# A change to a kernel

A Trainium2 kernel in raw Bass. Each change is traced through the code before it is run; then its result is given, and at the end why.

## The inputs

From the reference program:

~~~python
kernel_name = 'mk_flamingo_gated_d2_seqx_r8_8a2b3d'
~~~

The reference program's inputs, by name, type and shape:

~~~text
x: float32 [16, 64, 256]
ctx_1024: float32 [16, 64, 128]
mask_BxS2_bf1: bool [16, 64]
g_xattn: float32 [2]
g_ffn: float32 [2]
L0_xattn_Wq: float32 [256, 256]
L0_xattn_bq: float32 [256]
L0_xattn_Wk: float32 [128, 256]
L0_xattn_bk: float32 [256]
L0_xattn_Wv: float32 [128, 256]
L0_xattn_bv: float32 [256]
L0_xattn_Wkv_dca: float32 [128, 512]
L0_xattn_bkv_dca: float32 [512]
L0_xattn_qn_w: float32 [16]
L0_xattn_qn_b: float32 [16]
L0_xattn_kn_w: float32 [16]
L0_xattn_kn_b: float32 [16]
L0_xattn_kn_dca_w: float32 [16]
L0_xattn_kn_dca_b: float32 [16]
L0_xattn_Wo: float32 [256, 256]
L0_xattn_bo: float32 [256]
L0_ffn_gate_w: float32 [16, 256]
L0_ffn_Wg: float32 [16, 256, 64]
L0_ffn_Wu: float32 [16, 256, 64]
L0_ffn_Wd: float32 [16, 64, 256]
L0_ffn_sWg: float32 [256, 64]
L0_ffn_sWu: float32 [256, 64]
L0_ffn_sWd: float32 [64, 256]
L0_ffn_shared_gate_w: float32 [256, 1]
L1_xattn_Wq: float32 [256, 2048]
L1_xattn_Wk: float32 [128, 1024]
L1_xattn_Wv: float32 [128, 1024]
L1_xattn_Wo: float32 [2048, 256]
L1_ffn_lut: float32 [16]
L1_ffn_gate_idx: int32 [688, 256]
L1_ffn_up_idx: int32 [688, 256]
L1_ffn_down_idx: int32 [256, 688]
~~~

## The kernel

This version passes the check below. Parts that the changes do not touch are left out, as marked.

~~~python
from contextlib import ExitStack
import numpy as np
import concourse.bass as bass
from concourse import mybir
ALU = mybir.AluOpType
ACT = mybir.ActivationFunctionType
F32 = mybir.dt.float32
F32R = mybir.dt.float32r
BF16 = mybir.dt.bfloat16
I32 = mybir.dt.int32
U32 = mybir.dt.uint32
U8 = mybir.dt.uint8
AX = mybir.AxisListType.X
P = 128
B, S, D = 16, 64, 256
DV = 128
GROUPS = 4
TG = B * S // GROUPS
BG = TG // S
TILES = TG // P
DC = D // P
H0, HD0 = 16, 16
DCA = 16
MAIN = S - DCA
PARTS = ((0, MAIN), (MAIN, S))
# ... lines 26 to 30 left out
HALF = H1 // 2
PAIRS1 = HALF // 2
HG = H1 // GROUPS
INTER, LUT = 688, 16
FC = -(-INTER // P)
# ... lines 36 to 44 left out
NWA = 2 * DC * D + 4 * D
# ... lines 46 to 53 left out
        self.sem, self.per_group, self.n, self.base = sem, per_group, 0, 0
# ... lines 55 to 57 left out
    def up(self):
        self.n += 1
        return self.sem, 1
    def at(self, g, n):
        return self.sem, g * self.per_group + (n + self.base)
    def last(self, g):
        return self.at(g, self.n)
def build(nc, a):
    ctx = ExitStack()
    with ctx:
        def sb(name, shape, dt=F32):
            return ctx.enter_context(nc.sbuf_tensor(name, shape, dt))[:]
        def sem(name):
            return ctx.enter_context(nc.semaphore(name))
        def signals(phase, **per_group):
            return {k: Signal(sem(f"{phase}_{k}"), n) for k, n in per_group.items()}
        ps = ctx.enter_context(nc.psum_tensor("ps", [P, 8, 512], F32))[:]
# ... lines 75 to 78 left out
        ident, parity = const[:, 0:P], const[:, P:P + 2]
# ... lines 80 to 95 left out
        xT_hi = sb("xT_hi", [P, DC, TG], F32R)
        xT_lo = sb("xT_lo", [P, DC, TG], F32R)
        shared_r = sb("shared_r", [P, 2 * NWA], F32R)
        wB_hi = sb("wB_hi", [P, GROUPS * GB], F32R)
        wB_lo = sb("wB_lo", [P, GROUPS * GB], F32R)
        wS_hi = sb("wS_hi", [P, NWS], F32R)
# ... lines 102 to 108 stand in the diff
        wN_hi = sb("wN_hi", [P, H1, D], F32R)
        wN_lo = sb("wN_lo", [P, H1, D], F32R)
        work = sb("work", [P, 7800])
        workr = sb("workr", [P, 8 * TG + NSEL], F32R)
# ... lines 113 to 119 left out
        def split_tokens(v):
            return v.rearrange("p c n -> p (c n)")
        def bc_last(v, n):
            return v.unsqueeze(2).broadcast_to([v.shape[0], v.shape[1], n])
# ... lines 124 to 149 left out
        fg_hi, fu_hi, fd_hi = wF(wB_hi)
        fg_lo, fu_lo, fd_lo = wF(wB_lo)
        waited = sem("waited")
        const_in, gates_in, x0_in, x_in, ctxT_in, vec_in, lut_in, mask_in = (
            sem(n) for n in ("const_in", "gates_in", "x0_in", "x_in", "ctxT_in", "vec_in", "lut_in", "mask_in"))
        wA1_in, wA2_in, wS_in, sel_in, setup_pool, setup_act, setup_dve, out_done = (
            sem(n) for n in ("wA1_in", "wA2_in", "wS_in", "sel_in", "setup_pool", "setup_act", "setup_dve", "out_done"))
        ident_ready, mask_cleared = sem("ident_ready"), sem("mask_cleared")
# ... lines 158 to 168 stand in the diff
                     combT_done=1, combT_hi=1, combT_lo=1, gu_done=CH, tanh_ready=CH, h1=CH, h2=CH, bc_done=CH,
                     h3=CH, h_hi=CH, h_lo=CH, out_done=1, x_done=TILES, join_done=4, join_hi=4, join_lo=4)
        B_prep_in = sem("B_prep_in")
        C = signals("C", mask_ready=2, ctx_masked=TILES, cx_hi=1, cx_lo=1, q_done=2 * PAIRS1, q_ready=2 * PAIRS1,
                    scores_done=4, maxed=4, shifted=4, exp_ready=4, summed=4, recip_ready=4, probs_ready=4,
# ... lines 174 to 176 left out
        Dp = signals("D", gu_done=FC, tanh_ready=FC, h1=FC, h3=FC, h_hi=FC, h_lo=FC, out_done=1,
                     x_done=TILES)
        free_at_start = [s.start_at(n) for s, n in ((A["x_done"], 1), (Bp["x_done"], 1), (C["x_done"], 1),
                                                    (Dp["x_done"], 1), (Bp["join_lo"], 1), (Bp["h2"], 3), (Dp["h3"], 3))]
        def front_stats(dve, f, g):
            for t in range(TILES):
                nc.vector.bn_stats(stats[:, t, :], x[:, g * TILES + t, :]).then_inc(*front["stat"].up())
            for t in range(TILES):
                dve.wait_ge(*front["stat"].at(f, t + 1))
                dve.sem_inc(waited, 1)
                nc.vector.bn_aggr(mv[:, t, :], stats[:, t, :]).then_inc(*front["stat"].up())
            dve.wait_ge(*front["stat"].at(f, 4))
            nc.vector.tensor_scalar(ve, mv[:, :, 1], 1e-5, None, ALU.add).then_inc(*front["var_ready"].up())
# ... lines 190 to 197 left out
        def front_pool(pool, f):
            pool.wait_ge(*front["var_ready"].at(f, 1))
            nc.gpsimd.tensor_tensor(rstd, ve, expo, ALU.pow).then_inc(*front["rstd_ready"].up())
        def turn(src, to):
            for c in range(DC):
                for t in range(TILES):
                    last = nc.tensor.transpose(ps[:, to, c * TG + t * P:c * TG + (t + 1) * P],
                                               src[:, t, c * P:(c + 1) * P], ident)
            return last
# ... lines 207 to 218 stand in the diff
            pe.wait_ge(*front["lo_ready"].at(f, 1))
        def after(g):
            return (g + 1) % GROUPS
        def mm3(out, l_hi, l_lo, r_hi, r_lo, start, stop, loose=False):
            for i, (l, r) in enumerate(((l_hi, r_hi), (l_hi, r_lo), (l_lo, r_hi))):
                last = nc.tensor.matmul(out, l, r, start=start and i == 0, stop=stop and i == 2)
            return last
        take = carver(workA)
# ... lines 227 to 230 left out
        probs = take(TILES * 1024).rearrange("p (t k n) -> p t k n", t=TILES, n=S)
# ... lines 232 to 235 left out
        cols = take(NCOL)
        q_scale, q_shift = take(2), take(2)
        vnext = take(TILES * D).rearrange("p (t n) -> p t n", t=TILES)
        kx = take(DC * BG * PAIRS0 * S).rearrange("p (k a n) -> p k a n", a=PAIRS0, n=S)
# ... lines 240 to 249 stand in the diff
            pe.wait_ge(*A["ctx_hi"].at(n, 2))
            pe.wait_ge(*A["ctx_lo"].at(n, 2))
# ... lines 252 to 270 left out
        def pe_A_scores(pe, n, t):
            pe.wait_ge(*A["kT_ready"].at(n, 2 * PAIRS0))
            pe.wait_ge(*A["qx_ready"].at(n, 2))
            for c in range(DC):
                o = ps[:, 2 * t + c, :].rearrange("p (a b n) -> p a b n", a=PAIRS0, b=2)
# ... lines 276 to 283 stand in the diff
        def act_A_square(act, n):
            act.wait_ge(*A["kv_ready"].at(n, 4))
# ... lines 286 to 292 left out
        def act_A_qk(act, n):
            act.wait_ge(*A["qT_done"].at(n, 1))
            for h in range(2):
                nc.scalar.activation(qx[:, :, h, :], ps[:, 4, :].rearrange("p (k n) -> p k n", n=S), ACT.Identity,
                                     scale=q_scale[:, h:h + 1], bias=q_shift[:, h:h + 1]
# ... lines 298 to 374 left out
        def pe_A_out(pe, g):
            pe.wait_ge(*A["an_hi"].at(g, 1))
            pe.wait_ge(*A["an_lo"].at(g, 1))
            for t in range(TILES):
                for c in range(DC):
                    last = mm3(ps[:, 7, t * D:(t + 1) * D], aT_hi[:, c, t * P:(t + 1) * P],
# ... lines 381 to 389 stand in the diff
                           ).then_inc(*A["pT_ready"].up())
        def act_A_an(act, g):
            act.wait_ge(*A["pv_done"].at(g, 1))
            for b in range(2):
                for h in range(2):
                    src = ps[S * h:S * h + S, 6:8, :].rearrange("p t (k b h n) -> p (t k) b h n", b=2, h=2, n=HD0)
                    dst = an[S * b:S * b + S].rearrange("p t (k h n) -> p (t k) h n", k=8, h=2)
                    nc.scalar.copy(dst[:, :, h, :], src[:, :, b, h, :]).then_inc(*A["an_ready"].up())
        def act_A_upper(act, g):
            act.wait_ge(*A["anT_done"].at(g, 1))
            nc.scalar.copy(split_tokens(aT_hi), ps[:, 6, :]).then_inc(*A["an_hi"].up())
# ... lines 401 to 417 stand in the diff
                nc.vector.tensor_reduce(smA[:, t, 16 * i:16 * i + 16], probs[:, t, :, lo:hi], AX,
                                        ALU.add).then_inc(*A["summed"].up())
            dve.wait_ge(*A["summed"].at(g, 2 * t + 2))
            nc.vector.reciprocal(rcA[:, t, :], smA[:, t, :]).then_inc(*A["recip_ready"].up())
# ... lines 422 to 444 left out
        def pe_A_start(pe):
# ... lines 446 to 448 left out
            front_pe(pe, 1, 7)
            pe_A_turn(pe, 0)
# ... lines 451 to 460 stand in the diff
            pe_A_values(pe, g, 0)
            if more:
# ... lines 463 to 475 left out
            if more:
                pe_A_scores(pe, n, 1)
        def act_A_start(act):
            act_A_ctx(act, 0)
# ... lines 480 to 485 stand in the diff
            act_A_k(act, 0)
            act.wait_ge(wS_in, 16)
            nc.scalar.copy(wS_hi, stage[:, GB:GB + NWS]).then_inc(setup_act, 1)
            act.wait_ge(sel_in, 16)
            act.wait_ge(padded, 3)
            nc.scalar.copy(sel[0:E + 1].rearrange("p k n -> p (k n)"), stage[0:E + 1, 0:NSEL]).then_inc(setup_act, 1)
        def act_A(act, g, more, two_more):
# ... lines 493 to 508 stand in the diff
            if more:
                front_upper(act, g + 2, 1)
            act_A_an(act, g)
            act_A_upper(act, g)
        def dve_A_start(dve):
# ... lines 514 to 559 left out
            nc.vector.tensor_tensor(wS_lo, stage[:, GB:GB + NWS], wS_hi.bitcast(F32),
# ... lines 561 to 574 stand in the diff
            dve_A_sum(dve, g, 1)
            if more:
# ... lines 577 to 601 left out
        take = carver(work)
# ... lines 603 to 609 left out
        th, h1, h2, h3 = ([take(TG) for _ in range(3)] for _ in range(4))
        take_r = carver(workr)
        h_hi, h_lo = ([take_r(TG) for _ in range(3)] for _ in range(2))
# ... lines 613 to 620 left out
        JOIN = ((wM_hi, wM_lo), (wM_hi, wM_lo), (wN_hi, wN_lo), (wN_hi, wN_lo))
        def rows_B(k):
            return P if k < EC else F
        def gate_of(k):
            return ps[:, (3, 4, 1)[k % 3], 0:TG]
        def up_of(k):
            return ps[:, (3, 4, 1)[k % 3], TG:2 * TG]
# ... lines 628 to 638 left out
            def gate_up(k):
                pe.wait_ge(*Bp["h2"].at(g, k - 2))
                if k < EC:
                    col = slice(k % 2 * P, k % 2 * P + P)
                    for o, w_hi, w_lo in ((gate_of(k), eg_hi, eg_lo), (up_of(k), eu_hi, eu_lo)):
                        for c in range(DC):
                            last = mm3(o, w_hi[:, k // 2, c, col],
                                       w_lo[:, k // 2, c, col], xT_hi[:, c, :], xT_lo[:, c, :], c == 0, c == DC - 1)
                else:
                    for c in range(DC):
                        last = mm3(gate_of(k), sgu_hi[:, c, :], sgu_lo[:, c, :], xT_hi[:, c, :],
                                   xT_lo[:, c, :], c == 0, c == DC - 1)
                last.then_inc(*Bp["gu_done"].up())
# ... lines 652 to 657 left out
            def down(k):
                pe.wait_ge(*Bp["h_hi"].at(g, k + 1))
                pe.wait_ge(*Bp["h_lo"].at(g, k + 1))
                n = rows_B(k)
                d_hi, d_lo = (ed_hi[:, k // 2, k % 2, :], ed_lo[:, k // 2, k % 2, :]) if k < EC else (sd_hi, sd_lo)
                for t in range(TILES):
                    last = mm3(ps[:, 6 + t, 0:D], h_hi[k % 3][0:n, t * P:(t + 1) * P],
                               h_lo[k % 3][0:n, t * P:(t + 1) * P], d_hi, d_lo, k == 0, k == EC)
                return last
# ... lines 667 to 715 left out
            def tanh(k):
                act.wait_ge(*Bp["gu_done"].at(g, k + 1))
                n = rows_B(k)
                nc.scalar.activation(th[k % 3][0:n], gate_of(k)[0:n], ACT.Tanh,
                                     scale=0.5).then_inc(*Bp["tanh_ready"].up())
            def upper(k):
                act.wait_ge(*Bp["h3"].at(g, k + 1))
                n = rows_B(k)
                nc.scalar.copy(h_hi[k % 3][0:n], h3[k % 3][0:n]).then_inc(*Bp["h_hi"].up())
# ... lines 725 to 838 left out
        take = carver(work)
# ... lines 840 to 844 left out
        take_r = carver(workr)
        pT_hi, pT_lo = (take_r(TILES * 512).rearrange("p (t n) -> p t n", t=TILES) for _ in range(2))
        cx_hi, cx_lo = (take_r(TILES * DV).rearrange("p (t n) -> p t n", t=TILES) for _ in range(2))
        ident_r = take_r(P)
        neg_max = take_r(4 * 8).rearrange("p (s n) -> p s n", s=4)
        z_hi, z_lo = (shared_r[:, i * HALF * TG:(i + 1) * HALF * TG].rearrange("p (h n) -> p h n", h=HALF)
                      for i in range(2))
        idx = stage[:, 0:sum(ROUNDS)].bitcast(I32)
        TURNED = ((5, 0), (0, 5))
# ... lines 854 to 861 stand in the diff
                return w[r][:, :, bass.ds(g * IG, IG)]
            return w[2][:, :, bass.ds(g * DG, DG)]
        def shape_r(v, r):
            return v.rearrange("p (c n) -> p c n", c=DC if r < 2 else FC)
# ... lines 866 to 879 left out
        def pe_C(pe, g, more):
# ... lines 881 to 911 left out
            def mix(u, t):
                n = u * BG + 2 * t
                if u == 0 and t == 0:
                    pe.wait_ge(*C["cx_lo"].at(g, 1))
                    pe.wait_ge(*C["q_ready"].at(g, 2 * PAIRS1))
                if t == 0:
                    pe.wait_ge(*C["pT_lo"].at(g, 2 * u + 2))
# ... lines 919 to 931 stand in the diff
                    pe.wait_ge(*C["z_lo"].at(g, u * BG + 2 * t + 2))
                    if t == 0:
                        pe.wait_ge(*C["x_done"].at(g, u))
# ... lines 935 to 941 left out
            every, first, second = range(HALF), range(HALF // 2), range(HALF // 2, HALF)
# ... lines 943 to 960 left out
            output(0, 1, first)
            turn_probs(1, 0)
            turn_probs(1, 1)
            front_pe(pe, 9 + g, 3)
# ... lines 965 to 974 stand in the diff
            act.wait_ge(*C["q_done"].at(g, n + 1))
            nc.scalar.copy(qt[:, n % PAIRS1].rearrange("p b h n -> p h b n"),
                           q_of(n).rearrange("p (h b n) -> p h b n", h=2, b=BG)
# ... lines 978 to 985 left out
        def act_C(act, g, more):
            def exps(u, s):
# ... lines 988 to 990 left out
                nc.scalar.activation(split_tokens(pC[:, s]), ps[:, 3 + s, :], ACT.Exp,
                                     scale=HD1 ** -0.5).then_inc(*C["exp_ready"].up())
            def upper_probs(u):
                for s in range(2):
                    act.wait_ge(*C["pT_done"].at(g, 2 * u + s + 1))
                    dst = pT_hi.rearrange("p t (j n) -> p t j n", j=PAIRS1)[:, :, 2 * s:2 * s + 2, :]
                    nc.scalar.copy(dst.rearrange("p t j n -> p j t n"),
                                   ps[:, TURNED[u][s], :].rearrange("p (j t n) -> p j t n", j=2, t=2)
                                   ).then_inc(*C["pT_hi"].up())
            def upper_z(u, k):
                act.wait_ge(*C["z_done"].at(g, u * BG + k + 1))
# ... lines 1002 to 1008 stand in the diff
                for j in steps:
                    nc.scalar.activation(lev[:, j, 0:n], bits[:, 0, 0:n], ACT.Identity, scale=lut_step[:, j:j + 1],
                                         bias=lut[:, 2 * j:2 * j + 1]).then_inc(*C["level1"].up())
            def upper_decoded(r):
                act.wait_ge(*C["chosen"].at(g, 3 * r + 3))
                nc.scalar.copy(decoded((fg_hi, fu_hi, fd_hi), g, r), shape_r(lev[:, 0, 0:ROUNDS[r]], r)
                               ).then_inc(*C["dec_hi"].up())
# ... lines 1016 to 1029 left out
            upper_decoded(0)
            exps(1, 0)
            level1(1, (5, 6))
            exps(1, 1)
# ... lines 1034 to 1056 stand in the diff
                                    ).then_inc(*C["mask_ready"].up())
            nc.vector.tensor_copy(ctx_g, ctx_T[:, bass.ds(g * TG, TG)]).then_inc(*C["mask_ready"].up())
# ... lines 1059 to 1065 left out
        def dve_C(dve, g, more):
            def top(u, s):
# ... lines 1068 to 1070 left out
                nc.vector.tensor_reduce(neg_max[:, n, :], sc, AX, ALU.max, negate=True).then_inc(*C["maxed"].up())
            def sums(u, s):
                n = 2 * u + s
                dve.wait_ge(*C["exp_ready"].at(g, n + 1))
                nc.vector.tensor_reduce(smC[:, n, :], pC[:, s], AX, ALU.add).then_inc(*C["summed"].up())
                dve.wait_ge(*C["summed"].at(g, n + 1))
                nc.vector.reciprocal(rcC[:, n, :], smC[:, n, :]).then_inc(*C["recip_ready"].up())
            def lower_probs(u):
                for s in range(2):
                    dve.wait_ge(*C["pT_hi"].at(g, 2 * u + s + 1))
                    lo, hi = (v.rearrange("p t (j n) -> p t j n", j=PAIRS1)[:, :, 2 * s:2 * s + 2, :]
                              .rearrange("p t j n -> p j t n") for v in (pT_lo, pT_hi))
                    nc.vector.tensor_tensor(lo, ps[:, TURNED[u][s], :].rearrange("p (j t n) -> p j t n", j=2, t=2),
                                            hi.bitcast(F32), ALU.subtract).then_inc(*C["pT_lo"].up())
# ... lines 1085 to 1091 stand in the diff
                dve.wait_ge(*C["out_done"].at(g, u + 1))
                if u:
                    dve.wait_ge(*C["x_done"].at(g, 1))
                xg = x[:, bass.ds(g * TILES, TILES), :]
                nc.vector.scalar_tensor_tensor(out=xg, in0=ps[:, 2, :].rearrange("p (t n) -> p t n", t=TILES),
                                               scalar=tg[:, 2:3], in1=xg, op0=ALU.mult,
                                               op1=ALU.add).then_inc(*C["x_done"].up())
            def take_bits(r, which):
                n, o = ROUNDS[r], sum(ROUNDS[:r])
                if r == 0 and which[0] == 0:
                    dve.wait_ge(C_idx_in, g * 16 + 16)
                elif which[0] == 0:
                    dve.wait_ge(*C["level1"].at(g, 8 * r))
                    dve.wait_ge(*C["chosen"].at(g, 3 * r))
                for bit in which:
                    nc.vector.tensor_scalar(bits[:, bit, 0:n], idx[:, o:o + n], 1 << bit, None,
                                            ALU.bitwise_and).then_inc(*C["bits"].up())
            def choose(r, steps):
                n = ROUNDS[r]
                dve.wait_ge(*C["level1"].at(g, 8 * r + 8))
                for i in steps:
                    step = 1 << i
                    left, right = (lev[:, k::2 * step, 0:n] for k in (0, step))
                    m = bits[:, i + 1:i + 2, 0:n].broadcast_to([P, 4 // step, n])
                    if i:
                        dve.wait_ge(*C["chosen"].at(g, 3 * r + i))
                    else:
                        dve.wait_ge(*C["bits"].at(g, 4 * r + 4))
                    dve.sem_inc(waited, 1)
                    nc.vector.copy_predicated(left, m, right).then_inc(*C["chosen"].up())
            every = (0, 1, 2, 3)
            top(0, 0)
            take_bits(0, every)
            top(0, 1)
            sums(0, 0)
# ... lines 1127 to 1132 stand in the diff
            choose(0, (2,))
            take_bits(1, (0,))
# ... lines 1135 to 1161 stand in the diff
                    n = 2 * u + s
                    pool.wait_ge(*C["recip_ready"].at(g, n + 1))
                    nc.gpsimd.tensor_tensor(pC[:, s], pC[:, s], bc_last(rcC[:, n, :], S),
                                            ALU.mult).then_inc(*C["probs_ready"].up())
            def level1(r, steps):
                n = ROUNDS[r]
                pool.wait_ge(*C["bits"].at(g, 4 * r + 1))
                if r and steps[0] == 0:
                    pool.wait_ge(*C["dec_lo"].at(g, r))
                pool.sem_inc(waited, 1)
                for j in steps:
                    nc.gpsimd.tensor_scalar(lev[:, j, 0:n], bits[:, 0, 0:n], lut_step[:, j:j + 1],
                                            lut[:, 2 * j:2 * j + 1], ALU.mult, ALU.add).then_inc(*C["level1"].up())
# ... lines 1175 to 1208 left out
        take = carver(work)
        fth, fh1, fh3 = ([take(TG) for _ in range(3)] for _ in range(3))
        take_r = carver(workr)
# ... lines 1212 to 1290 stand in the diff
                                        ALU.subtract).then_inc(*Dp["h_lo"].up())
        def sp_D(sp, g):
            sp.wait_ge(*Dp["x_done"].at(g, TILES))
# ... lines 1294 to 1297 left out
        def _(sp):
# ... lines 1299 to 1331 left out
        def _(pe):
# ... lines 1333 to 1344 left out
            pe.wait_ge(*Bp["x_done"].at(GROUPS, 0))
            pe.wait_ge(ident_ready, 1)
            pe_C_start(pe)
            with pe.Fori(0, GROUPS - 1) as g:
# ... lines 1349 to 1358 stand in the diff
            nc.scalar.copy(wA_hi[:, 0:NWC], stage[:, 0:NWC]).then_inc(wA_hi_ready, 1)
            act.wait_ge(wA2_in, 16)
            nc.scalar.copy(wA_hi[:, NWC:], stage[:, NWC:NWA]).then_inc(wA_hi_ready, 1)
# ... lines 1362 to 1375 left out
            act.wait_ge(*Bp["x_done"].at(GROUPS, 0))
            nc.scalar.copy(ident_r, ident).then_inc(ident_ready, 1)
            act_C_start(act)
# ... lines 1379 to 1388 stand in the diff
                dve.sem_inc(signal, n)
            dve_A_start(dve)
            with dve.Fori(0, GROUPS - 2) as g:
# ... lines 1392 to 1401 left out
            front_stats(dve, 9, 1)
            dve_C_context(dve, 0)
# ... lines 1404 to 1412 stand in the diff
            nc.gpsimd.memset(workAr[:, 0:4 * TG].bitcast(F32), 0.0).then_inc(setup_pool, 1)
            nc.gpsimd.memset(kx.rearrange("p k a n -> p (k a n)"), 0.0).then_inc(setup_pool, 1)
# ... lines 1415 to 1425 left out
            with pool.Fori(0, GROUPS) as g:
                pool_B(pool, g)
            pool.wait_ge(setup_dve, 6)
            pool.wait_ge(*Bp["x_done"].at(GROUPS, 0))
# ... lines 1430 to 1440 stand in the diff
    f = {}
    f["x"] = i["x"].reshape(GROUPS * TILES, P, D)
    c = i["ctx_1024"].reshape(B * S, DV)
# ... lines 1444 to 1473 left out
    up = [i[n].T.reshape(DC, P, GROUPS, IG).transpose(2, 1, 0, 3).reshape(GROUPS, P, -1)
          for n in ("L1_ffn_gate_idx", "L1_ffn_up_idx")]
# ... lines 1476 to 1506 left out
~~~

## The check

Each version is built for the chip and then run in the instruction-level simulator with its race detector on. The run must end, and the outputs must be finite and agree with the reference within bounds. A version can fail by a data race, a semaphore race, a deadlock, NaN or inf, wrong values, a read of memory that it has not written, or a refusal by the build. The simulator fills memory that was never written with NaN and refuses most reads of bytes that still belong to an earlier tile.

## Change 1, to the kernel above

~~~diff
--- before.py
+++ after.py
@@ -102,7 +102,7 @@
         wS_lo = sb("wS_lo", [P, NWS], F32R)
         stage = sb("stage", [P, GCW])
         with nc.sbuf_tensor("workA", [P, 13248], F32) as early, \
-                nc.sbuf_tensor("workAr", [P, 4 * TG + 2 * DC * TG], F32R) as early_r:
+                nc.sbuf_tensor("workAr", [P, 4 * TG + 2 * DC * TG + TILES * 32 + P], F32R) as early_r:
             workA, workAr = early[:], early_r[:]
         wM_hi = sb("wM_hi", [P, H1, D], F32R)
         wM_lo = sb("wM_lo", [P, H1, D], F32R)
@@ -158,11 +158,12 @@
         front = signals("front", stat=4, var_ready=1, rstd_ready=1, xn_ready=2, xT_done=1, hi_ready=1, lo_ready=1)
         A = signals("A", dve=4, act=1, ctx_hi=2, ctx_lo=2, kv_done=2, q_done=1, kv_ready=6, q_ready=1,
                     squared=1, grp_var=1, grp_guess=1, scaled=1, qT_done=2, kT_ready=2 * PAIRS0,
-                    qx_ready=2, scores_done=2, maxed=4, shifted=4, exp_ready=2, summed=4, recip_ready=2,
+                    qx_ready=2, scores_done=2, maxed=4, shifted=2, exp_ready=2, summed=4, recip_ready=2,
                     probs_ready=4, pT_done=2, pT_ready=2, pv_done=1, an_ready=4, anT_done=1, an_hi=1, an_lo=1,
                     o_done=1, o_biased=1, x_done=1, prep_hi=1, prep_lo=1)
         centred, wA_hi_ready, wA_lo_ready = sem("centred"), sem("wA_hi_ready"), sem("wA_lo_ready")
         A_prep_in = sem("A_prep_in")
+        ident_A_ready = sem("ident_A_ready")
         padded = sem("padded")
         CH = EC + 1
         Bp = signals("B", dve=12, logits_done=1, shifted=1, exp_ready=1, gate_ready=1, comb_ready=2,
@@ -207,12 +208,12 @@
         def front_pe(pe, f, to):
             pe.wait_ge(*front["xn_ready"].at(f, TILES))
             turn(xn, to).then_inc(*front["xT_done"].up())
-        def front_upper(act, f, to):
+        def front_upper(act, f, to, hi=xT_hi):
             act.wait_ge(*front["xT_done"].at(f, 1))
-            nc.scalar.copy(split_tokens(xT_hi), ps[:, to, :]).then_inc(*front["hi_ready"].up())
-        def front_lower(dve, f, to):
+            nc.scalar.copy(split_tokens(hi), ps[:, to, :]).then_inc(*front["hi_ready"].up())
+        def front_lower(dve, f, to, hi=xT_hi, lo=xT_lo):
             dve.wait_ge(*front["hi_ready"].at(f, 1))
-            nc.vector.tensor_tensor(split_tokens(xT_lo), ps[:, to, :], split_tokens(xT_hi).bitcast(F32),
+            nc.vector.tensor_tensor(split_tokens(lo), ps[:, to, :], split_tokens(hi).bitcast(F32),
                                     ALU.subtract).then_inc(*front["lo_ready"].up())
         def x_split(pe, f):
             pe.wait_ge(*front["hi_ready"].at(f, 1))
@@ -240,10 +241,12 @@
         qx = take(2 * DC * TG).rearrange("p (k h n) -> p k h n", h=2, n=S)
         an = take(TILES * D).rearrange("p (t n) -> p t n", t=TILES)
         gsum, gssq, gvar, gln, guess, gsq, gfix, grs = (take(64) for _ in range(8))
-        mxA, smA, rcA = (take(64).rearrange("p (t n) -> p t n", t=TILES) for _ in range(3))
+        smA, rcA = (take(64).rearrange("p (t n) -> p t n", t=TILES) for _ in range(2))
         take_r = carver(workAr)
         ctxm = [take_r(TG).rearrange("p (b n) -> p b n", b=BG) for _ in range(4)]
         aT_hi, aT_lo = (take_r(DC * TG).rearrange("p (c n) -> p c n", c=DC) for _ in range(2))
+        neg_maxA = take_r(TILES * 32).rearrange("p (t n) -> p t n", t=TILES)
+        ident_A = take_r(P)
         def ctx_rows(g, lo, hi):
             return ctx_T[:, bass.ds(g * TG, TG)].rearrange("p (b n) -> p b n", b=BG)[:, :, lo:hi]
         def pe_A_kv(pe, n):
@@ -276,8 +279,18 @@
                 for b in range(2):
                     k = c * BG + 2 * t + b
                     last = nc.tensor.matmul(o[:, :, b, :], qx[:, k].rearrange("p h n -> p (h n)"),
-                                            kx[:, k], start=True, stop=True)
+                                            kx[:, k], start=b == 0, stop=False,
+                                            skip_group_check=True)
             last.then_inc(*A["scores_done"].up())
+        def pe_A_shift(pe, g, t):
+            pe.wait_ge(*A["maxed"].at(g, 2 * t + 2))
+            for c in range(2):
+                o = ps[:, 2 * t + c, :].rearrange("p (k n) -> p k n", n=S)
+                for i, (lo, hi) in enumerate(PARTS):
+                    first = 16 * i + 8 * c
+                    last = nc.tensor.matmul(o[:, :, lo:hi], ident_A, bc_last(neg_maxA[:, t, first:first + 8], hi - lo),
+                                            start=False, stop=True, skip_group_check=True)
+            last.then_inc(*A["shifted"].up())
         def act_A_ctx(act, n):
             for i, (lo, hi) in enumerate(PARTS):
                 nc.scalar.copy(ctxm[2 * i][:, :, lo:hi], ctx_rows(n, lo, hi)).then_inc(*A["ctx_hi"].up())
@@ -381,9 +394,9 @@
                                aT_lo[:, c, t * P:(t + 1) * P], wo_hi[:, c, :], wo_lo[:, c, :], c == 0, c == DC - 1)
             last.then_inc(*A["o_done"].up())
         def act_A_exp(act, g, t):
-            act.wait_ge(*A["shifted"].at(g, 2 * t + 2))
-            v = split_tokens(probs[:, t])
-            nc.scalar.activation(v, v, ACT.Exp, scale=HD0 ** -0.5).then_inc(*A["exp_ready"].up())
+            act.wait_ge(*A["shifted"].at(g, t + 1))
+            nc.scalar.activation(split_tokens(probs[:, t]), split_tokens(ps[:, 2 * t:2 * t + 2, :]), ACT.Exp,
+                                 scale=HD0 ** -0.5).then_inc(*A["exp_ready"].up())
         def act_A_probs(act, g, t):
             act.wait_ge(*A["pT_done"].at(g, t + 1))
             nc.scalar.copy(split_tokens(pT[:, t]), split_tokens(ps[:, 2 * t:2 * t + 2, :])
@@ -401,17 +414,12 @@
         def act_A_prep(act, g):
             act.wait_ge(A_prep_in, g * 16 + 16)
             nc.scalar.copy(wB_hi[:, bass.ds(g * GB, GB)], stage[:, 0:GB]).then_inc(*A["prep_hi"].up())
-        def dve_A_shift(dve, g, t):
+        def dve_A_top(dve, g, t):
             dve.wait_ge(*A["scores_done"].at(g, t + 1))
             s = split_tokens(ps[:, 2 * t:2 * t + 2, :]).rearrange("p (k n) -> p k n", n=S)
             for i, (lo, hi) in enumerate(PARTS):
-                nc.vector.tensor_reduce(mxA[:, t, 16 * i:16 * i + 16], s[:, :, lo:hi], AX,
-                                        ALU.max).then_inc(*A["maxed"].up())
-            for i, (lo, hi) in enumerate(PARTS):
-                dve.wait_ge(*A["maxed"].at(g, 2 * t + i + 1))
-                nc.vector.tensor_tensor(probs[:, t, :, lo:hi], s[:, :, lo:hi],
-                                        bc_last(mxA[:, t, 16 * i:16 * i + 16], hi - lo),
-                                        ALU.subtract).then_inc(*A["shifted"].up())
+                nc.vector.tensor_reduce(neg_maxA[:, t, 16 * i:16 * i + 16], s[:, :, lo:hi], AX,
+                                        ALU.max, negate=True).then_inc(*A["maxed"].up())
         def dve_A_sum(dve, g, t):
             dve.wait_ge(*A["exp_ready"].at(g, t + 1))
             for i, (lo, hi) in enumerate(PARTS):
@@ -451,10 +459,13 @@
             for t in range(TILES):
                 pe_A_scores(pe, 0, t)
             pe_A_kv(pe, 1)
+            pe.wait_ge(ident_A_ready, 1)
         def pe_A(pe, g, more, two_more):
             n = g + 1
             if more:
                 pe_A_q(pe, n)
+            pe_A_shift(pe, g, 0)
+            pe_A_shift(pe, g, 1)
             pe_A_probs(pe, g, 0)
             if more:
                 pe.wait_ge(*A["q_ready"].at(n, 1))
@@ -480,6 +491,8 @@
             front_upper(act, 0, 7)
             act_A_square(act, 0)
             act_A_guess(act, 0)
+            act.wait_ge(const_in, 16)
+            nc.scalar.copy(ident_A, ident).then_inc(ident_A_ready, 1)
             front_upper(act, 1, 7)
             act_A_ctx(act, 1)
             act_A_qk(act, 0)
@@ -493,16 +506,14 @@
             n = g + 1
             act_A_prep(act, g)
             act_A_exp(act, g, 0)
+            act_A_exp(act, g, 1)
             if more:
                 act_A_square(act, n)
                 act_A_guess(act, n)
-            else:
-                act_A_exp(act, g, 1)
             if two_more:
                 act_A_ctx(act, g + 2)
             act_A_probs(act, g, 0)
             if more:
-                act_A_exp(act, g, 1)
                 act_A_qk(act, n)
                 act_A_k(act, n)
             act_A_probs(act, g, 1)
@@ -561,14 +572,14 @@
                                     ALU.subtract).then_inc(setup_dve, 1)
         def dve_A(dve, g, more, two_more):
             n = g + 1
-            dve_A_shift(dve, g, 0)
+            dve_A_top(dve, g, 0)
+            dve_A_top(dve, g, 1)
             if more:
                 dve_A_kv(dve, n)
                 dve_A_q(dve, n)
             dve_A_sum(dve, g, 0)
             if more:
                 dve_A_var(dve, n)
-            dve_A_shift(dve, g, 1)
             if more:
                 front_stats(dve, g + 2, (g + 2) % GROUPS)
                 dve_A_scale(dve, n)
@@ -854,8 +865,8 @@
         def q_of(n):
             return ps[:, (1, 7)[n % 2], :]
         POOL_LEVEL1 = 5
-        def z_of(n):
-            return ps[:, (6, 7, 1, 5, 6, 0, 5, 4)[n], :]
+        def z_of(n, more):
+            return ps[:, (6, 7, 1, 5, 6, 0, 5, 4 if more else 7)[n], :]
         ctx_g = stage[:, sum(ROUNDS):sum(ROUNDS) + TG]
         def decoded(w, g, r):
             if r < 2:
@@ -919,13 +930,13 @@
                 if u:
                     pe.wait_ge(*C["z_lo"].at(g, n - 2))
                 top, low = slice(0, S), slice(S, 2 * S)
-                nc.tensor.matmul(z_of(n), cx_hi[top, t, :], pT_hi[top, t, :], start=True, stop=False)
-                nc.tensor.matmul(z_of(n + 1), cx_hi[low, t, :], pT_hi[low, t, :], start=True, stop=False)
-                nc.tensor.matmul(z_of(n), cx_hi[top, t, :], pT_lo[top, t, :], start=False, stop=False)
-                nc.tensor.matmul(z_of(n + 1), cx_hi[low, t, :], pT_lo[low, t, :], start=False, stop=False)
-                nc.tensor.matmul(z_of(n), cx_lo[top, t, :], pT_hi[top, t, :], start=False,
+                nc.tensor.matmul(z_of(n, more), cx_hi[top, t, :], pT_hi[top, t, :], start=True, stop=False)
+                nc.tensor.matmul(z_of(n + 1, more), cx_hi[low, t, :], pT_hi[low, t, :], start=True, stop=False)
+                nc.tensor.matmul(z_of(n, more), cx_hi[top, t, :], pT_lo[top, t, :], start=False, stop=False)
+                nc.tensor.matmul(z_of(n + 1, more), cx_hi[low, t, :], pT_lo[low, t, :], start=False, stop=False)
+                nc.tensor.matmul(z_of(n, more), cx_lo[top, t, :], pT_hi[top, t, :], start=False,
                                  stop=True).then_inc(*C["z_done"].up())
-                nc.tensor.matmul(z_of(n + 1), cx_lo[low, t, :], pT_hi[low, t, :], start=False,
+                nc.tensor.matmul(z_of(n + 1, more), cx_lo[low, t, :], pT_hi[low, t, :], start=False,
                                  stop=True).then_inc(*C["z_done"].up())
             def output(u, t, heads):
                 if heads[0] == 0:
@@ -965,10 +976,13 @@
             output(0, 1, second)
             mix(1, 0)
             mix(1, 1)
-            if more:
-                x_split(pe, 9 + g)
+            x_split(pe, 9 + g)
+            if more:
                 for n in range(PAIRS1):
                     pe_C_query(pe, g + 1, n)
+            else:
+                pe_D_gate_up(pe, 0, 0)
+                pe_D_gate_up(pe, 0, 1)
             output(1, 0, every)
             output(1, 1, every)
         def act_C_query(act, g, n):
@@ -1002,7 +1016,7 @@
                 if u and k == 0:
                     act.wait_ge(*C["out_done"].at(g, 1))
                 nc.scalar.copy(z_hi[:, :, k * S:(k + 1) * S],
-                               z_of(u * BG + k).rearrange("p (h n) -> p h n", h=HALF)).then_inc(*C["z_hi"].up())
+                               z_of(u * BG + k, more).rearrange("p (h n) -> p h n", h=HALF)).then_inc(*C["z_hi"].up())
             def level1(r, steps):
                 n = ROUNDS[r]
                 act.wait_ge(*C["bits"].at(g, 4 * r + 1))
@@ -1034,23 +1048,33 @@
             level1(1, (7,))
             upper_probs(1)
             front_upper(act, 9 + g, 3)
-            upper_z(1, 0)
-            upper_z(1, 1)
-            upper_z(1, 2)
-            upper_z(1, 3)
-            if more:
+            if more:
+                upper_z(1, 0)
+                upper_z(1, 1)
+                upper_z(1, 2)
+                upper_z(1, 3)
+                upper_decoded(1)
                 act.wait_ge(*C["scores_done"].at(g, 3))
                 act_C_query(act, g + 1, 0)
+                level1(2, (5,))
                 act_C_query(act, g + 1, 1)
-            upper_decoded(1)
-            if more:
                 act.wait_ge(*C["scores_done"].at(g, 4))
+                level1(2, (6,))
                 act_C_query(act, g + 1, 2)
-            level1(2, (5, 6, 7))
-            if more:
+                level1(2, (7,))
                 act_C_query(act, g + 1, 3)
                 act_C_context(act, g + 1)
-            upper_decoded(2)
+                upper_decoded(2)
+            else:
+                for k in range(BG):
+                    upper_z(1, k)
+                act_D_tanh(act, 0, 0)
+                act_D_tanh(act, 0, 1)
+                upper_decoded(1)
+                act_D_upper(act, 0, 0)
+                act_D_upper(act, 0, 1)
+                level1(2, (5, 6, 7))
+                upper_decoded(2)
         def dve_C_context(dve, g):
             nc.vector.tensor_scalar(mask_rows[0:1], mask_row8[:, bass.ds(g * TG, TG)].unsqueeze(1)
                                     .broadcast_to([1, 2, TG]), -1.0, MASKED, ALU.add, ALU.mult
@@ -1085,7 +1109,7 @@
             def lower_z(u, k):
                 dve.wait_ge(*C["z_hi"].at(g, u * BG + k + 1))
                 nc.vector.tensor_tensor(z_lo[:, :, k * S:(k + 1) * S],
-                                        z_of(u * BG + k).rearrange("p (h n) -> p h n", h=HALF),
+                                        z_of(u * BG + k, more).rearrange("p (h n) -> p h n", h=HALF),
                                         z_hi[:, :, k * S:(k + 1) * S].bitcast(F32),
                                         ALU.subtract).then_inc(*C["z_lo"].up())
             def add(u):
@@ -1127,6 +1151,8 @@
             front_norm(dve, 9 + g, after(g))
             sums(0, 1)
             choose(0, (0,))
+            if more:
+                front_stats(dve, 10 + g, after(g + 1))
             lower_probs(0)
             choose(0, (1,))
             top(1, 0)
@@ -1135,27 +1161,32 @@
             lower_z(0, 0)
             lower_z(0, 1)
             top(1, 1)
+            sums(1, 0)
             lower_z(0, 2)
             lower_z(0, 3)
-            sums(1, 0)
+            sums(1, 1)
             take_bits(1, (1, 2, 3))
-            sums(1, 1)
-            choose(1, (0,))
             lower_probs(1)
             front_lower(dve, 9 + g, 3)
-            lower_z(1, 0)
-            lower_z(1, 1)
-            lower_z(1, 2)
-            lower_z(1, 3)
+            if more:
+                choose(1, (0, 1, 2))
+                take_bits(2, (0,))
+            for k in range(BG):
+                lower_z(1, k)
             add(0)
-            choose(1, (1, 2))
-            take_bits(2, every)
-            if more:
-                front_stats(dve, 10 + g, after(g + 1))
+            if more:
+                take_bits(2, (1, 2, 3))
                 dve_C_context(dve, g + 1)
-            choose(2, (0, 1, 2))
-            add(1)
-            dve.wait_ge(*C["x_done"].at(g, 2))
+                choose(2, (0, 1, 2))
+                add(1)
+                dve.wait_ge(*C["x_done"].at(g, 2))
+            else:
+                dve_D_hidden(dve, 0, 0)
+                choose(1, (0, 1, 2))
+                dve_D_hidden(dve, 0, 1)
+                take_bits(2, every)
+                add(1)
+                choose(2, (0, 1, 2))
         def pool_C(pool, g):
             def scale(u):
                 for s in range(2):
@@ -1212,79 +1243,96 @@
         fh_hi, fh_lo = ([take_r(TG) for _ in range(3)] for _ in range(2))
         def rows_D(k):
             return P if k < FC - 1 else FLAST
+        xT_odd = [shared_r[:, i * DC * TG:(i + 1) * DC * TG].rearrange("p (c n) -> p c n", c=DC) for i in range(2)]
+        def xT_D(g):
+            return (xT_odd if g % 2 else (xT_hi, xT_lo))
+        def pe_D_gate_up(pe, g, k):
+            hi, lo = xT_D(g)
+            pe.wait_ge(*Dp["h3"].at(g, k - 2))
+            for o, w_hi, w_lo in ((gate_of(k), fg_hi, fg_lo), (up_of(k), fu_hi, fu_lo)):
+                for c in range(DC):
+                    last = mm3(o, w_hi[:, c, k * P:(k + 1) * P],
+                               w_lo[:, c, k * P:(k + 1) * P], hi[:, c, :], lo[:, c, :], c == 0, c == DC - 1)
+            last.then_inc(*Dp["gu_done"].up())
+        def pe_D_down(pe, g, k):
+            n = rows_D(k)
+            if k == 0:
+                pe.wait_ge(*Dp["x_done"].at(g, 0))
+            pe.wait_ge(*Dp["h_hi"].at(g, k + 1))
+            pe.wait_ge(*Dp["h_lo"].at(g, k + 1))
+            for t in range(TILES):
+                last = mm3(ps[:, 6 + t, 0:D], fh_hi[k % 3][0:n, t * P:(t + 1) * P],
+                           fh_lo[k % 3][0:n, t * P:(t + 1) * P], fd_hi[0:n, k, :], fd_lo[0:n, k, :],
+                           k == 0, k == FC - 1)
+            if k == FC - 1:
+                last.then_inc(*Dp["out_done"].up())
         def pe_D(pe, g, more):
-            x_split(pe, 12 + g)
-            def gate_up(k):
-                pe.wait_ge(*Dp["h3"].at(g, k - 2))
-                for o, w_hi, w_lo in ((gate_of(k), fg_hi, fg_lo), (up_of(k), fu_hi, fu_lo)):
-                    for c in range(DC):
-                        last = mm3(o, w_hi[:, c, k * P:(k + 1) * P],
-                                   w_lo[:, c, k * P:(k + 1) * P], xT_hi[:, c, :], xT_lo[:, c, :], c == 0, c == DC - 1)
-                last.then_inc(*Dp["gu_done"].up())
-            def down(k):
-                n = rows_D(k)
-                if k == 0:
-                    pe.wait_ge(*Dp["x_done"].at(g, 0))
-                pe.wait_ge(*Dp["h_hi"].at(g, k + 1))
-                pe.wait_ge(*Dp["h_lo"].at(g, k + 1))
-                for t in range(TILES):
-                    last = mm3(ps[:, 6 + t, 0:D], fh_hi[k % 3][0:n, t * P:(t + 1) * P],
-                               fh_lo[k % 3][0:n, t * P:(t + 1) * P], fd_hi[0:n, k, :], fd_lo[0:n, k, :],
-                               k == 0, k == FC - 1)
-                return last
-            gate_up(0)
-            gate_up(1)
             for k in range(2, FC):
-                gate_up(k)
+                pe_D_gate_up(pe, g, k)
+                pe_D_down(pe, g, k - 2)
+                if more and k == FC - 2:
+                    front_pe(pe, 13 + g, 0)
+            if more:
+                x_split(pe, 13 + g)
+                pe_D_gate_up(pe, g + 1, 0)
+            pe_D_down(pe, g, FC - 2)
+            if more:
+                pe_D_gate_up(pe, g + 1, 1)
+            pe_D_down(pe, g, FC - 1)
+        def act_D_tanh(act, g, k):
+            n = rows_D(k)
+            act.wait_ge(*Dp["gu_done"].at(g, k + 1))
+            nc.scalar.activation(fth[k % 3][0:n], gate_of(k)[0:n], ACT.Tanh,
+                                 scale=0.5).then_inc(*Dp["tanh_ready"].up())
+        def act_D_upper(act, g, k):
+            n = rows_D(k)
+            act.wait_ge(*Dp["h3"].at(g, k + 1))
+            nc.scalar.copy(fh_hi[k % 3][0:n], fh3[k % 3][0:n]).then_inc(*Dp["h_hi"].up())
+        def act_D(act, g, more):
+            for k in range(2, FC):
+                act_D_tanh(act, g, k)
+                if k > 2:
+                    act_D_upper(act, g, k - 1)
+                if more and k == FC - 2:
+                    front_upper(act, 13 + g, 0, xT_D(g + 1)[0])
+            if more:
+                act_D_tanh(act, g + 1, 0)
+            act_D_upper(act, g, FC - 1)
+            if more:
+                act_D_upper(act, g + 1, 0)
+                act_D_tanh(act, g + 1, 1)
+                act_D_upper(act, g + 1, 1)
+        def dve_D_hidden(dve, g, k):
+            n = rows_D(k)
+            dve.wait_ge(*Dp["tanh_ready"].at(g, k + 1))
+            nc.vector.scalar_tensor_tensor(out=fh1[k % 3][0:n], in0=fth[k % 3][0:n], scalar=1.0,
+                                           in1=gate_of(k)[0:n], op0=ALU.add,
+                                           op1=ALU.mult).then_inc(*Dp["h1"].up())
+            dve.wait_ge(*Dp["h1"].at(g, k + 1))
+            nc.vector.scalar_tensor_tensor(out=fh3[k % 3][0:n], in0=fh1[k % 3][0:n], scalar=0.5,
+                                           in1=up_of(k)[0:n], op0=ALU.mult,
+                                           op1=ALU.mult).then_inc(*Dp["h3"].up())
+        def dve_D(dve, g, more):
+            if more:
+                front_stats(dve, 13 + g, g + 1)
+            for k in range(2, FC):
                 if more and k == FC - 1:
-                    front_pe(pe, 13 + g, 0)
-                down(k - 2)
-            down(FC - 2)
-            down(FC - 1).then_inc(*Dp["out_done"].up())
-        def act_D(act, g, more):
-            def tanh(k):
-                n = rows_D(k)
-                act.wait_ge(*Dp["gu_done"].at(g, k + 1))
-                nc.scalar.activation(fth[k % 3][0:n], gate_of(k)[0:n], ACT.Tanh,
-                                     scale=0.5).then_inc(*Dp["tanh_ready"].up())
-            def upper(k):
-                n = rows_D(k)
-                act.wait_ge(*Dp["h3"].at(g, k + 1))
-                nc.scalar.copy(fh_hi[k % 3][0:n], fh3[k % 3][0:n]).then_inc(*Dp["h_hi"].up())
-            tanh(0)
-            for k in range(1, FC):
-                tanh(k)
-                upper(k - 1)
-            if more:
-                front_upper(act, 13 + g, 0)
-            upper(FC - 1)
-        def dve_D(dve, g, more):
-            for k in range(FC):
+                    front_lower(dve, 13 + g, 0, *xT_D(g + 1))
+                dve_D_hidden(dve, g, k)
                 if more and k == 2:
-                    front_stats(dve, 13 + g, g + 1)
-                if more and k == 3:
                     front_norm(dve, 13 + g, g + 1)
-                n = rows_D(k)
-                dve.wait_ge(*Dp["tanh_ready"].at(g, k + 1))
-                nc.vector.scalar_tensor_tensor(out=fh1[k % 3][0:n], in0=fth[k % 3][0:n], scalar=1.0,
-                                               in1=gate_of(k)[0:n], op0=ALU.add,
-                                               op1=ALU.mult).then_inc(*Dp["h1"].up())
-                dve.wait_ge(*Dp["h1"].at(g, k + 1))
-                nc.vector.scalar_tensor_tensor(out=fh3[k % 3][0:n], in0=fh1[k % 3][0:n], scalar=0.5,
-                                               in1=up_of(k)[0:n], op0=ALU.mult,
-                                               op1=ALU.mult).then_inc(*Dp["h3"].up())
-            if more:
-                front_lower(dve, 13 + g, 0)
+            if more:
+                dve_D_hidden(dve, g + 1, 0)
+                dve_D_hidden(dve, g + 1, 1)
             dve.wait_ge(*Dp["out_done"].at(g, 1))
             for t in range(TILES):
                 xt = x[:, g * TILES + t, :]
                 nc.vector.scalar_tensor_tensor(out=xt, in0=ps[:, 6 + t, 0:D], scalar=tg[:, 3:4], in1=xt,
                                                op0=ALU.mult, op1=ALU.add).then_inc(*Dp["x_done"].up())
-            dve.wait_ge(*Dp["x_done"].at(g, TILES))
         def pool_D(pool, g, more):
+            if more:
+                front_pool(pool, 13 + g)
             for k in range(FC):
-                if more and k == 2:
-                    front_pool(pool, 13 + g)
                 n = rows_D(k)
                 pool.wait_ge(*Dp["h_hi"].at(g, k + 1))
                 nc.gpsimd.tensor_tensor(fh_lo[k % 3][0:n], fh3[k % 3][0:n], fh_hi[k % 3][0:n].bitcast(F32),
@@ -1349,10 +1397,8 @@
                 pe_C(pe, g, True)
             pe_C(pe, GROUPS - 1, False)
             pe.wait_ge(*C["dec_lo"].at(GROUPS, 0))
-            pe.wait_ge(*C["x_done"].at(GROUPS, 0))
-            with pe.Fori(0, GROUPS - 1) as g:
-                pe_D(pe, g, True)
-            pe_D(pe, GROUPS - 1, False)
+            for g in range(GROUPS):
+                pe_D(pe, g, g + 1 < GROUPS)
         @block.scalar
         def _(act):
             act.wait_ge(centred, 3)
@@ -1379,10 +1425,8 @@
             with act.Fori(0, GROUPS - 1) as g:
                 act_C(act, g, True)
             act_C(act, GROUPS - 1, False)
-            act.wait_ge(*C["x_done"].at(GROUPS, 0))
-            with act.Fori(0, GROUPS - 1) as g:
-                act_D(act, g, True)
-            act_D(act, GROUPS - 1, False)
+            for g in range(GROUPS):
+                act_D(act, g, g + 1 < GROUPS)
         @block.vector
         def _(dve):
             for signal, n in free_at_start:
@@ -1404,9 +1448,8 @@
             with dve.Fori(0, GROUPS - 1) as g:
                 dve_C(dve, g, True)
             dve_C(dve, GROUPS - 1, False)
-            with dve.Fori(0, GROUPS - 1) as g:
-                dve_D(dve, g, True)
-            dve_D(dve, GROUPS - 1, False)
+            for g in range(GROUPS):
+                dve_D(dve, g, g + 1 < GROUPS)
         @block.gpsimd
         def _(pool):
             nc.gpsimd.memset(expo, -0.5).then_inc(setup_pool, 1)
@@ -1430,11 +1473,9 @@
             with pool.Fori(0, GROUPS - 1) as g:
                 pool_C(pool, g)
             pool_C(pool, GROUPS - 1)
-            pool.wait_ge(*C["x_done"].at(GROUPS, 0))
-            with pool.Fori(0, GROUPS - 1) as g:
-                pool_D(pool, g, True)
-            pool_D(pool, GROUPS - 1, False)
-        for name, phase, times in (("A", A, 3), ("B", Bp, 1), ("C", C, 2), ("D", Dp, 2)):
+            for g in range(GROUPS):
+                pool_D(pool, g, g + 1 < GROUPS)
+        for name, phase, times in (("A", A, 3), ("B", Bp, 1), ("C", C, 2), ("D", Dp, GROUPS)):
             for key, s in phase.items():
                 assert s.n == times * s.per_group, (name, key, s.n, s.per_group)
 def laid_out(i):
~~~

### Trace

1. Hunks in order.
- `workAr` grows by 64+128 columns.
- A's `shifted` becomes 2 per group; `ident_A_ready` is new.
- `front_upper`/`front_lower` take target buffers.
- `mxA` goes; `neg_maxA` and `ident_A` arrive.
- `pe_A_scores` uses `start=b == 0`; `pe_A_shift` adds minus the maximum in banks 0-3.
- `act_A_exp` reads PSUM and writes `probs`; `dve_A_shift` becomes `dve_A_top`; PE, ACT and DVE orders in A change.
- `z_of` takes `more`: its last bank is 7 instead of 4 in the final group.
- The final `pe_C`, `act_C` and `dve_C` run D chunks 0 and 1 of group 0. The other C groups reorder `level1`, `choose` and `front_stats`.
- D is unrolled and overlapped across groups, with odd groups' xT in `shared_r`. Several `x_done` waits go, and the D count becomes `GROUPS`.

2. Is the A accumulation sound? Bank 2t+c receives b=0 with start, which clears the bank's bits, then b=1 without start on disjoint columns. The Trainium skill's PSUM page says a clear bit means overwrite, so b=1 lands as written. `pe_A_shift` then finds every bit set and adds. For t=1, c=1, i=1, `first` is 24: `neg_maxA[:, 1, 24:32]` holds the second part of heads 8-15, which is what bank 3 holds. The slices end at 32. Rounding the maximum to F32R shifts numerator and sum alike.

3. Who orders those accesses? `maxed` reaches 4g+2t+2 before shift t, so both DVE reads are finished. `shifted` reaches 2g+t+1 at the last of the four matmuls, and ACT then reads banks 2t and 2t+1. While shift 1 writes banks 2-3, ACT may read banks 0-1: different banks. DVE overwrites `neg_maxA` for g+1 only after `scores_done` of g+1, issued by PE after shift g; matmuls complete in order. Counts are 3*2 for `shifted` and 3*4 for `maxed`, as the assertion asks.

4. `probs` now has ACT as first writer. Its previous readers are DVE sum, Pool multiply and PE transpose, chained through `recip_ready` and `probs_ready`; PE's next shift is behind the transpose. That chain closes the reuse. `ident_A` is written after `const_in`, and PE waits `ident_A_ready` before the first `pe_A`.

5. Does a cycle arise in A? ACT's exp now depends on PE, and PE first runs `pe_A_q(n)`. Its body is left out. The visible producer of the next xT, `front_upper(act, g + 2, 1)`, belongs to the preceding group's turn. `dve_A_top(g,1)` needs scores already issued by the preceding turn. No printed line closes a cycle.

6. Memory: `workA` ends at column 13248 and `workAr` now at 15488. ACT's queries 0-3 with `n % PAIRS1`, and z banks split into `h=HALF` by 64 columns, fit H1=16. Then wM and wN take 4*4096=16384 columns over the freed space, so the growth lies under `wN_lo`, first written in B's join after A's work. `work` itself starts beyond it.

7. C, ordinary groups. `choose(1)` needs level1 at 16. ACT issues steps 5-7 before `upper_probs(1)`, and the old DVE order demanded this total even sooner. Then `take_bits(2,(0,))` brings bits to 9, which lets ACT's split `level1(2,...)` proceed. ACT writes `lev` 5-7 after `choose(1)` has read them, while the decoded value is in `lev` 0. `choose(2)` waits for 24, whose ACT part stands behind queries; those queries precede `output(1,...)` on PE and need no `add(1)`. No cycle.

8. The earlier `front_stats(10+g)` follows `front_norm(9+g)`, so statistics for 9+g have been consumed. At g=0 it reads x group 2, at g=1 group 3, at g=2 group 0. The last is final because group 0's C adds ended two turns earlier.

9. Final C group. z 4..7 use banks 6, 0, 5, 7. Bank 7 held z 1; `mix(1,1)` waits z_lo n-2=4, so all four first-half readers are done. D chunk 0 uses bank 3 after `x_split(12)`, whose `lo_ready` proves the transpose was read. Chunk 1 uses bank 4; `turn_probs(1,1)` is behind its exp and sum. Initial h3 base 3 makes the waits 1 and 2, already met.

10. Are weights decoded for columns 0:256? IG=688/4=172, so they belong to groups 0 and 1, whereas group 3 is decoding. PE in group 3 depends on later ACT and Pool signals than those decodes. The old global `dec_lo` wait still stands before chunk 2 and every down projection.

11. Do D scratch buffers hit live C data? Chunks 0,1 write `work` columns 0:512, 768:1280 and 1536:2048. The C carving of `work` is in left-out lines 840-844, so whether `lev` or `bits` occupies them is not visible. If `qt` and `pC` come first, both are dead here, being read before `gu_done`. On `workr`, `fh_hi` covers pT_hi and the first lower buffers cover the pT_hi tail and pT_lo head; mix(1,*) precedes `gate_up` on PE, closing these overlaps.

12. Final-group cycle test: ACT tanh 0,1 needs PE gate_up; PE needs front_lower, which precedes lower_z. DVE hidden 0, choose(1), hidden 1, take_bits, add(1), choose(2) each need signals already issued or independent. Pool's `front_pool(13)` waits for `dve_D(0)`'s stats; until then only h_lo is delayed, and C output does not need it.

13. D across groups: gate_up(g+1,0) waits `(g+1)*6+1`, actual h3 count 6(g+1)-2, thus chunk 3 has left bank 3. Chunk 1 similarly waits for chunk 4. PE has done down(3) before gate_up(g+1,0), down(4) before gate_up(g+1,1), and down(5) before chunk 2. So the modulo-3 fh3, fh_hi and fh_lo slots are free; ACT has completed the matching upper too. DVE reaches front_lower before hidden 5, fed by ACT at k=4 and PE after down(2). The out_done wait comes after hidden(g+1,1), none of which down(5) blocks.

14. `xT_odd` covers shared_r 0:1024 of 4096, former z_hi; front_pe(13) follows C's outputs on PE. Even buffers are rewritten during the following odd group, after all old gate_up calls. The removed x_done waits leave x group 3 to be read in `dve_D(2)`, after many DVE waits on later DVE increments. D gu_done totals 2+4*4+3*2=24.

15. The riskiest access is ACT's early `fth` write into `work`. For `pC` and `qt`, `gu_done` behind PE's last reads closes it; its placement is unseen. No printed line yields a fault, so the forecast is a pass with residual risk in that layout and in hidden `pe_A_q` waits.

Verdict before the run: it passes the check (chance of passing: 80 in 100).

### Result

The version passed the check.

## Why change 1 passed

A near version failed with a data race:

~~~text
PsumBankConflict: PSUM bank conflict (core 0): Activation READ(ps) and the earlier PE WRITE(ps) both use PSUM bank 7, partitions 0-31, and nothing orders them: the earlier instruction is PE instruction #1466 and engine Activation is only synchronized with PE instructions through #1448.
Prior Instruction I-1249 :  PE Matmult out=[dt.float32@ps_set+3584:[[4096, 128], [1, 256]]] in=[dt.float32r@xT_hi_set+256:[[512, 128], [1, 256]], dt.float32r@wM_lo_set+640:[[4096, 128], [1, 128]]] start_tensor_calc=False stop_tensor_calc=True tile_size=(128, 128) tile_position=(0, 0) 
[cut]
~~~

From that version to this one:

~~~diff
--- before.py
+++ after.py
@@ -866,6 +866,6 @@
             return ps[:, (1, 7)[n % 2], :]
         POOL_LEVEL1 = 5
-        def z_of(n):
-            return ps[:, (6, 7, 1, 5, 6, 0, 5, 7)[n], :]
+        def z_of(n, more):
+            return ps[:, (6, 7, 1, 5, 6, 0, 5, 4 if more else 7)[n], :]
         ctx_g = stage[:, sum(ROUNDS):sum(ROUNDS) + TG]
         def decoded(w, g, r):
@@ -931,11 +931,11 @@
                     pe.wait_ge(*C["z_lo"].at(g, n - 2))
                 top, low = slice(0, S), slice(S, 2 * S)
-                nc.tensor.matmul(z_of(n), cx_hi[top, t, :], pT_hi[top, t, :], start=True, stop=False)
-                nc.tensor.matmul(z_of(n + 1), cx_hi[low, t, :], pT_hi[low, t, :], start=True, stop=False)
-                nc.tensor.matmul(z_of(n), cx_hi[top, t, :], pT_lo[top, t, :], start=False, stop=False)
-                nc.tensor.matmul(z_of(n + 1), cx_hi[low, t, :], pT_lo[low, t, :], start=False, stop=False)
-                nc.tensor.matmul(z_of(n), cx_lo[top, t, :], pT_hi[top, t, :], start=False,
+                nc.tensor.matmul(z_of(n, more), cx_hi[top, t, :], pT_hi[top, t, :], start=True, stop=False)
+                nc.tensor.matmul(z_of(n + 1, more), cx_hi[low, t, :], pT_hi[low, t, :], start=True, stop=False)
+                nc.tensor.matmul(z_of(n, more), cx_hi[top, t, :], pT_lo[top, t, :], start=False, stop=False)
+                nc.tensor.matmul(z_of(n + 1, more), cx_hi[low, t, :], pT_lo[low, t, :], start=False, stop=False)
+                nc.tensor.matmul(z_of(n, more), cx_lo[top, t, :], pT_hi[top, t, :], start=False,
                                  stop=True).then_inc(*C["z_done"].up())
-                nc.tensor.matmul(z_of(n + 1), cx_lo[low, t, :], pT_hi[low, t, :], start=False,
+                nc.tensor.matmul(z_of(n + 1, more), cx_lo[low, t, :], pT_hi[low, t, :], start=False,
                                  stop=True).then_inc(*C["z_done"].up())
             def output(u, t, heads):
@@ -1017,5 +1017,5 @@
                     act.wait_ge(*C["out_done"].at(g, 1))
                 nc.scalar.copy(z_hi[:, :, k * S:(k + 1) * S],
-                               z_of(u * BG + k).rearrange("p (h n) -> p h n", h=HALF)).then_inc(*C["z_hi"].up())
+                               z_of(u * BG + k, more).rearrange("p (h n) -> p h n", h=HALF)).then_inc(*C["z_hi"].up())
             def level1(r, steps):
                 n = ROUNDS[r]
@@ -1110,5 +1110,5 @@
                 dve.wait_ge(*C["z_hi"].at(g, u * BG + k + 1))
                 nc.vector.tensor_tensor(z_lo[:, :, k * S:(k + 1) * S],
-                                        z_of(u * BG + k).rearrange("p (h n) -> p h n", h=HALF),
+                                        z_of(u * BG + k, more).rearrange("p (h n) -> p h n", h=HALF),
                                         z_hi[:, :, k * S:(k + 1) * S].bitcast(F32),
                                         ALU.subtract).then_inc(*C["z_lo"].up())
~~~

The easiest place to break is the PSUM bank of z 7. After `mix(1, 1)`, PE goes on to other work before `output(1, ...)` waits for `z_lo`, so z 7 may still be unread.

With `more`, that work is `pe_C_query` for the next group, and `q_of` puts odd queries in bank 7. `4 if more else 7` keeps z 4 to 7 in banks 6, 0, 5, 4, clear of the query banks 1 and 7. In the final group the work is `pe_D_gate_up(pe, 0, 1)`, whose gate and up outputs use bank 4, so z 7 moves to bank 7, where no query follows.

The near version used 7 in every group. Its message shows a PE write at ps offset 3584, which is 7*512, from `xT_hi` and `wM_lo`: an odd query. The unordered Activation read is likely `upper_z(1, 3)`; the message does not name it. The kernel before the change had 4 throughout and no D chunk there.

The rule comes from the message and the PSUM page: two engines on one bank and quadrant need an order. Bank 4 in every group was not run.

On a chip. No chip run of this version is shown, and a pass in the simulator leaves that open.

The trace in hindsight. The forecast was right. Step 9 decided the final group: z 4 to 7 in banks 6, 0, 5, 7, D chunks in banks 3 and 4, and `mix(1,1)` waiting for `z_lo` 4. Step 7 left a gap: it followed the ordinary groups' queries only for cycles and never set `q_of` banks 1 and 7 beside z 7 in bank 4, the risk the near run shows. Steps 5, 11 and 15 rested on left-out lines: the waits in `pe_A_q` and the C carving of `work`. The pass settles both in the simulator: no hang and no race over `work` was reported.

To carry over. When PE work is issued between a matmul and the wait for its readers, list the PSUM banks of that work for each branch of the loop, ordinary and last, against the banks still unread.
